# A change to a kernel

A Trainium2 kernel in raw Bass. Each change is traced through the code before it is run; then its result is given, and at the end why.

## The inputs

From the reference program:

~~~python
kernel_name = 'mk_gnn_preln_d4_gnn_r32_75fcd3'
~~~

The reference program's inputs, by name, type and shape:

~~~text
x: float32 [3125, 128]
src: int32 [100000]
dst: int32 [100000]
edge_type_16: int32 [100000]
edge_weight: float32 [100000]
L0_gnn_beta: float32 [1]
L0_gnn_eps: float32 [1]
L1_gnn_W1: float32 [128, 128]
L1_gnn_att_src1: float32 [4, 32]
L1_gnn_att_dst1: float32 [4, 32]
L1_gnn_b1: float32 [128]
L1_gnn_W2: float32 [128, 128]
L1_gnn_att_src2: float32 [4, 32]
L1_gnn_att_dst2: float32 [4, 32]
L1_gnn_b2: float32 [128]
L2_gnn_W: float32 [3, 128, 128]
L2_gnn_b: float32 [3, 128]
L2_gnn_gamma: float32 [3, 128]
L2_gnn_beta: float32 [3, 128]
L3_gnn_rel_weights: float32 [16, 128, 128]
L3_gnn_w_lin: float32 [128, 128]
L3_gnn_b_lin: float32 [128]
~~~

## The kernel

This version passes the check below. Parts that the changes do not touch are left out, as marked.

~~~python
from contextlib import ExitStack, contextmanager
import concourse.bass as bass
from concourse import mybir
FP32 = mybir.dt.float32
I32 = mybir.dt.int32
BF16 = mybir.dt.bfloat16
ALU = mybir.AluOpType
ACT = mybir.ActivationFunctionType
AX = mybir.AxisListType
P = 128
N_NODES, D = 3125, 128
N_EDGES = 100000
NT = -(-N_NODES // P)
NPAD = NT * P
LAST_ROWS = N_NODES - (NT - 1) * P
NC_ = -(-N_EDGES // P)
FULL_CHUNKS = N_EDGES // P
TAIL = N_EDGES - FULL_CHUNKS * P
CB = -(-NC_ // P)
NPAIRS = NC_ + NT - 1
G = 4
R = 4
U = R * G
B = 8
BITS = 12
BIT = 2.0 ** 50
ITERS = -(-NPAIRS // U)
NPP = CB * P
NPAIRS_PAD = ITERS * U
HEADS, HC = 4, 32
GROW = D + HEADS
GROW3 = GROW + 3 * HEADS
L0_ROW = D + 2
N_RELS = 16
EPS = 1e-5
# ... lines 36 to 41 stand in the diff
    def __call__(self, ins):
        self.n += 1
        ins.then_inc(self.sem, 1)
        self.eng.wait_ge(self.sem, self.base + self.n)
@contextmanager
def phase(nc):
    sems = []
    with ExitStack() as ctx:
        def give_back():
            for s in sems:
                nc.sync.sem_clear(s)
                nc.release_semaphore(s)
        ctx.callback(give_back)
        def sb(name, shape, dt=FP32):
            return ctx.enter_context(nc.sbuf_tensor(f"{name}_{nc.next_id()}", shape, dt))
        def ps(name, shape, dt=FP32):
            return ctx.enter_context(nc.psum_tensor(f"{name}_{nc.next_id()}", shape, dt))
        def sem(name, for_pool_dma=False):
            s = nc.alloc_semaphore(f"{name}_{nc.next_id()}")
            if not for_pool_dma:
                sems.append(s)
            return s
        yield sb, ps, sem, (lambda: ctx.enter_context(nc.Block()))
def bc(ap, n):
    return ap.unsqueeze(len(ap.shape)).to_broadcast([*ap.shape, n])
def mid(ap, n):
    return ap.unsqueeze(1).to_broadcast([ap.shape[0], n, ap.shape[1]])
def at(i, n=1):
    return bass.ds(i, n)
FETCH_BLOCK = 256
def loop(eng, n):
    eng.addr_align(FETCH_BLOCK)
    return eng.Fori(0, n)
def setup(nc, a, m):
    with phase(nc) as (sb, ps, sem, block_):
        raw = [sb(f"raw{k}", [P, CB, P], I32) for k in range(3)]
        w_raw = sb("w_raw", [P, CB, P])
        rec = sb("rec", [P, CB, 4, P])
# ... lines 80 to 88 left out
        below = sb("below", [P, NC_ - 1])
# ... lines 90 to 96 left out
        tile_all_i, tile_all = sb("tile_all_i", [P, NPP], I32), sb("tile_all", [P, NPP])
        tile_first = sb("tile_first", [1, NPP])
        last_pair, last_pair_i = sb("last_pair", [P, 1]), sb("last_pair_i", [P, 1], I32)
        hi_i = sb("hi_i", [P, NPP], I32)
        psum = ps("tp", [P, 2, 4, P])
        made, loaded, ends_in, cleared = sem("made"), sem("loaded"), sem("ends_in"), sem("cleared")
        keyed, spread, coded = sem("keyed"), sem("spread"), sem("coded")
        chunks_known, recs_in, pairs_in = sem("chunks_known"), sem("recs_in", True), sem("pairs_in")
        rec_ready, tile_ready, tile_out, row_in = sem("rec_ready"), sem("tile_ready"), sem("tile_out"), sem("row_in")
        word = sb("word", [1, 1 + NPP // G])
        ends_known, rows_spread = sem("ends_known"), sem("rows_spread")
        stored, local, turned, taken, d_, b_in = sem("stored"), sem("local"), sem("turned"), sem("taken"), sem("d"), sem("b_in")
        block = block_()
# ... lines 110 to 160 left out
        def _(dve):
# ... lines 162 to 211 left out
            for b in range(CB):
                last = v.tensor_scalar(rec_pair[:, b, P:2 * P], rec_pair[:, b, P:2 * P], tile_128[:, b:b + 1], None, ALU.subtract)
                step(last)
            v.nop().then_inc(local, 1)
            for b in range(CB):
                dve.wait_ge(turned, 2 * b + 1)
                q = psum[:, 0, :, :]
                cols = slice(b * P, b * P + P)
# ... lines 220 to 223 left out
                v.tensor_scalar(m.ev_pair[:, cols], q[:, 2, :], m.beta[:, 0:1], None, ALU.mult).then_inc(taken, 1)
                dve.wait_ge(turned, 2 * b + 2)
                step(v.tensor_copy(m.src_col[:, cols], psum[:, 1, 0, :]))
                v.tensor_copy(m.ev_col[:, cols], psum[:, 1, 1, :]).then_inc(taken, 1)
# ... lines 228 to 232 left out
        def _(pe):
            pe.wait_ge(local, 1)
            pe.wait_ge(rec_ready, 1)
            for b in range(CB):
                if b:
                    pe.wait_ge(taken, 2 * b - 1)
                for k in range(4):
                    last = nc.tensor.transpose(psum[:, 0, k, :], rec_pair[:, b, k * P:(k + 1) * P], m.ident[:, :])
                last.then_inc(turned, 1)
                if b:
                    pe.wait_ge(taken, 2 * b)
                nc.tensor.transpose(psum[:, 1, 0, :], rec[:, b, 0, :], m.ident[:, :])
                nc.tensor.transpose(psum[:, 1, 1, :], ev[:, b, :], m.ident[:, :]).then_inc(turned, 1)
def source_softmax(nc, m):
    blocks = -(-NC_ // B)
# ... lines 248 to 250 left out
    with phase(nc) as (sb, ps, sem, block_):
# ... lines 252 to 254 left out
        unit = sb("unit", [P, 1])
        onehot = sb("onehot", [P, 2, B, P])
        same = sb("same", [P, 2, B, P], BF16)
        mx, below, ex, mates, per_mate, share = (sb(n, [P, 2, B]) for n in ("mx", "below", "ex", "mates", "per_mate", "share"))
        hi1 = sb("hi1", [P, 2, B, NT])
        moved = sb("moved", [P, 2, B, 3 * NT])
        chunk_max = sb("chunk_max", [P, B, NT])
        block_max, new_max, block_sum = sb("block_max", [P, NT]), sb("new_max", [P, NT]), sb("block_sum", [P, NT])
        gap, shrink = sb("gap", [P, B + 1, NT]), sb("shrink", [P, B + 1, NT])
        scaled = sb("scaled", [P, B, NT])
        alike = ps("alike", [P, 2, B, P])
        psum = ps("node", [P, 2, B, P])
# ... lines 267 to 274 stand in the diff
                for tile in (left[b], right[b]):
                    sp.dma_start(tile[1:, :], m.bits_dram[:, at(blk * (B * P), B * P)]).then_inc(bits_in[b], 16)
                sp.dma_start(values[b][:, :], m.values_dram[:, at(blk * (B * P), B * P)]).then_inc(bits_in[b], 16)
            load(0, 0)
            load(1, 1)
            sp.wait_ge(laid, 1)
            load(2, 0)
            with loop(sp, blocks // 2) as i:
                for b in range(2):
                    blk = i * 2 + b
                    sp.wait_ge(laid, blk + 2)
                    sp.nop(nofuse=True)
                    load(blk + 3, 1 - b)
        @block.vector
        def _(dve):
# ... lines 290 to 296 left out
            v.memset(m.seg_max[:, :], -BIG).then_inc(d_, 1)
            def place(n, b):
                v.tensor_tensor(onehot[:, b, :, :], mid(m.iota[:, :], B), bc(m.lo_col[:, at(n * B, B)], P), ALU.is_equal)
            def begin(n, b):
                cols = at(n * B, B)
                v.tensor_tensor(hi1[:, b, :, :], mid(m.iota[:, 0:NT], B), bc(m.hi_col[:, cols], NT), ALU.is_equal)
                dve.wait_ge(laid, n + 1)
                v.tensor_reduce(mx[:, b, :], alike[:, b, :, :], AX.X, ALU.max).then_inc(peaked, 1)
                dve.wait_ge(peaked, n + 1)
                v.tensor_tensor(below[:, b, :], m.ev_col[:, cols], mx[:, b, :], ALU.subtract).then_inc(gap1, 1)
            def complete(n, b):
# ... lines 308 to 311 left out
                v.tensor_tensor(share[:, b, :], mx[:, b, :], per_mate[:, b, :], ALU.mult).then_inc(shared, 1)
                v.tensor_tensor(moved[:, b, :, 0:NT], hi1[:, b, :, :], bc(ex[:, b, :], NT), ALU.mult)
                dve.wait_ge(shared, n * 2 + 2)
                v.tensor_tensor(moved[:, b, :, NT:W2], hi1[:, b, :, :], bc(share[:, b, :], NT), ALU.mult).then_inc(ready, 1)
# ... lines 316 to 320 left out
            with loop(dve, blocks // 2) as i:
                for b in range(2):
# ... lines 323 to 333 left out
                    v.tensor_tensor(gap[:, B, :], m.seg_max[:, :], new_max[:, :], ALU.subtract).then_inc(gap2, 1)
# ... lines 335 to 343 left out
        def _(act):
            def weigh(n, b):
# ... lines 346 to 349 left out
                nc.scalar.activation(ex[:, b, :], below[:, b, :], ACT.Exp).then_inc(exp1, 1)
# ... lines 351 to 361 left out
        def _(pe):
            def lay(b, loads):
                pe.wait_ge(bits_in[b], loads)
                for half in range(2):
                    cols = slice(half * 512, (half + 1) * 512)
                    out = alike[:, b, half * 4:half * 4 + 4, :].rearrange("p u e -> p (u e)")
                    nc.tensor.matmul(out, ones3[:, :], values[b][:, cols], start=True, stop=False, skip_group_check=True)
                    for u in range(half * 4, half * 4 + 4):
                        c = slice(u * P, (u + 1) * P)
                        last = nc.tensor.matmul(alike[:, b, u, :], left[b][:, c], right[b][:, c], start=False, stop=True, skip_group_check=True)
                last.then_inc(laid, 1)
            def move(n, b):
                pe.wait_ge(ready, n + 1)
                for u in range(B):
                    last = nc.tensor.matmul(psum[:, b, u, 0:3 * NT], onehot[:, b, u, :], moved[:, b, u, :], start=True, stop=True)
                last.then_inc(summed, 1)
# ... lines 378 to 381 left out
            lay(0, 96)
            move(0, 0)
            with loop(pe, blocks // 2) as i:
                for b in range(2):
                    blk = i * 2 + b
# ... lines 387 to 392 stand in the diff
        sq = sb("sq", [P, NT, D])
        d_, var_ready, root = sem("d"), sem("var_ready"), sem("root")
        block = block_()
        @block.vector
        def _(dve):
            v = nc.vector
            step = Chain(dve, d_)
            step(v.tensor_reduce(total[:, :], m.x[:, :, :], AX.X, ALU.add))
            step(v.tensor_scalar(total[:, :], total[:, :], 1.0 / D, None, ALU.mult))
            step(v.tensor_tensor(out[:, :, 0:D], m.x[:, :, :], bc(total[:, :], D), ALU.subtract))
            step(v.tensor_tensor(sq[:, :, :], out[:, :, 0:D], out[:, :, 0:D], ALU.mult))
            step(v.tensor_reduce(var[:, :], sq[:, :, :], AX.X, ALU.add))
            v.tensor_scalar(var[:, :], var[:, :], 1.0 / D, EPS, ALU.mult, ALU.add).then_inc(var_ready, 1)
            dve.wait_ge(root, 1)
# ... lines 407 to 410 left out
        def _(act):
            act.wait_ge(var_ready, 1)
            nc.scalar.activation(var[:, :], var[:, :], ACT.Sqrt).then_inc(root, 1)
def l0_table(nc, m):
    with phase(nc) as (sb, ps, sem, block_):
        sq, rows = sb("sq", [P, NT, D]), sb("rows", [P, NT, L0_ROW])
        norm, den = sb("norm", [P, NT]), sb("den", [P, NT])
        d_, n2, root, ready, out = sem("d"), sem("n2"), sem("root"), sem("ready"), sem("out")
        block = block_()
        @block.vector
        def _(dve):
# ... lines 422 to 427 left out
            dve.wait_ge(root, 1)
# ... lines 429 to 432 left out
            v.tensor_tensor(rows[:, :, 0:D], m.h[:, :, :], bc(den[:, :], D), ALU.mult).then_inc(ready, 1)
        @block.scalar
        def _(act):
            act.wait_ge(n2, 1)
            nc.scalar.activation(norm[:, :], norm[:, :], ACT.Sqrt).then_inc(root, 1)
        @block.sync
        def _(sp):
            sp.wait_ge(ready, 1)
            sp.dma_start(m.l0_dram.rearrange("(t p) w -> p t w", p=P), rows[:, :, :]).then_inc(out, 16)
            sp.wait_ge(out, 16)
# ... lines 443 to 447 left out
    for gi in range(ITERS * R):
# ... lines 449 to 454 left out
def edge_sum(nc, m, table, index=None, weight=None, mode="plain"):
    with phase(nc) as (sb, ps, sem, block_):
# ... lines 457 to 466 left out
        total = ps("total", [P, 8 * 512])
# ... lines 468 to 471 left out
        cleared, placed, termed, weighed, hot, summed, scaled_up, closed, d_ = (sem(n) for n in (
            "cleared", "placed", "termed", "weighed", "hot", "summed", "scaled_up", "closed", "d"))
        block = block_()
        if gathers:
            @block.gpsimd
            def _(pool):
                fetch_groups(nc, pool, index, table, ring, fetched, summed if mode == "plain" else scaled_up)
        else:
            @block.sync
            def _(sp):
                with loop(sp, ITERS) as i:
                    for g in range(R):
                        sp.wait_ge(scaled_up, i * R + g + 1)
                        sp.nop(nofuse=True)
                        sp.dma_start(ring[:, g * G:(g + 1) * G, :],
                                     table[at((i * R + g) * (G * P), G * P), :].rearrange("(u p) w -> p u w", p=P)).then_inc(fetched[g], 16)
# ... lines 488 to 599 left out
        row_no, hit, which = sb("row_no", [P, G, HEADS]), sb("hit", [P, G, HEADS]), sb("which", [P, G, HEADS])
# ... lines 601 to 605 left out
        upto = sb("upto", [P, HEADS, NPAIRS_PAD])
        spread = ps("spread", [P, 2, 2, HEADS * P])
# ... lines 608 to 610 left out
        ring_free, placed, hot, spr, red, noted, flip, turned, made, counted, d_ = (
            sem(n) for n in ("ring_free", "placed", "hot", "spr", "red", "noted", "flip", "turned", "made", "counted", "d"))
        block = block_()
        @block.gpsimd
        def _(pool):
            nc.gpsimd.iota(row_no[:, :, :], [[-NTERM, G], [-1, HEADS]], 0, 1, allow_small_or_imprecise_dtypes=True).then_inc(counted, 1)
            fetch_groups(nc, pool, m.src_pair, m.gat_dram, ring, fetched, ring_free)
# ... lines 618 to 722 left out
def gat_expand(nc, m):
    with phase(nc) as (sb, ps, sem, block_):
        W = 2 * HEADS
# ... lines 726 to 732 left out
        placed, hot, flip, turn, expd, noted, made, d_ = (sem(n) for n in ("placed", "hot", "flip", "turn", "expd", "noted", "made", "d"))
        block = block_()
# ... lines 735 to 796 left out
        psum = ps("flip", [P, 2, 4, P])
        flipped, taken = sem("flipped"), sem("taken")
        block = block_()
        groups = [range(t, min(t + 4, NT)) for t in range(0, NT, 4)]
        @block.tensor
        def _(pe):
            for g, tiles in enumerate(groups):
                if g >= 2:
                    pe.wait_ge(taken, g - 1)
                for k, t in enumerate(tiles):
                    last = nc.tensor.transpose(psum[:, g % 2, k, :], src[:, t, 0:D], m.ident[:, :])
                last.then_inc(flipped, 1)
        @block.scalar
        def _(act):
            for g, tiles in enumerate(groups):
                act.wait_ge(flipped, g + 1)
                n = len(tiles)
                nc.scalar.activation(dst[:, tiles[0] * P:(tiles[0] + n) * P].rearrange("p (k e) -> p k e", k=n),
                                     psum[:, g % 2, 0:n, :], ACT.Copy).then_inc(taken, 1)
def project(nc, m, weight, out, scale=None):
    with phase(nc) as (sb, ps, sem, block_):
        w = sb("w", [P, D])
        psum = ps("proj", [P, 4, 512])
        w_in, done, taken = sem("w_in"), sem("done"), sem("taken")
        block = block_()
        @block.sync
        def _(sp):
            sp.dma_start(w[:, :], weight).then_inc(w_in, 16)
        @block.tensor
        def _(pe):
            pe.wait_ge(w_in, 16)
            for t in range(NT):
                if t >= 4:
                    pe.wait_ge(taken, t - 3)
                nc.tensor.matmul(psum[:, t % 4, 0:D], m.hT[:, t * P:(t + 1) * P], w[:, :], start=True, stop=True).then_inc(done, 1)
        @block.scalar
        def _(act):
            for t in range(NT):
                act.wait_ge(done, t + 1)
                kw = {} if scale is None else {"scale": scale[:, t:t + 1]}
                nc.scalar.activation(out[:, t, 0:D], psum[:, t % 4, 0:D], ACT.Copy, **kw).then_inc(taken, 1)
def store_table(nc, table, rows):
    with phase(nc) as (sb, ps, sem, block_):
        out = sem("out")
        block = block_()
        @block.sync
        def _(sp):
            sp.dma_start(table.rearrange("(t p) w -> p t w", p=P), rows).then_inc(out, 16)
            sp.wait_ge(out, 16)
# ... lines 846 to 850 left out
        d_, ready, root = sem("d"), sem("ready"), sem("root")
        block = block_()
# ... lines 853 to 869 left out
        def _(act):
            act.wait_ge(ready, 1)
            nc.scalar.activation(safe[:, :], safe[:, :], ACT.Sqrt).then_inc(root, 1)
def gat_layer(nc, m, weight, att_src, att_dst, bias):
    flip_nodes(nc, m, m.h, m.hT)
    rows = m.acc2
    with phase(nc) as (sb0, ps0, sem0, block0):
        hw = sb0("hw", [P, NT, D])
        project(nc, m, weight, hw)
        with phase(nc) as (sb, ps, sem, block_):
            att = [sb(f"att{k}", [P, D]) for k in range(2)]
            prod = sb("prod", [P, NT, D])
            parts = sb("parts", [P, NT, 3, HEADS], BF16)
            rest, back = sb("rest", [P, NT, HEADS]), sb("back", [P, NT, HEADS])
            att_in, d_ = sem("att_in"), sem("d")
            block = block_()
            @block.sync
            def _(sp):
                for k, v in enumerate((att_src, att_dst)):
                    sp.dma_start(att[k][:, :], row_of(v.rearrange("h c -> (h c)"))).then_inc(att_in, 16)
# ... lines 890 to 904 left out
    with phase(nc) as (sb, ps, sem, block_):
        tmp, own = sb("tmp", [P, NT, HEADS]), sb("own", [P, NT, HEADS])
        d_, ready, exped = sem("d"), sem("ready"), sem("exped")
        block = block_()
# ... lines 909 to 919 left out
        def _(act):
            act.wait_ge(ready, 1)
            nc.scalar.activation(m.own[:, :, :], own[:, :, :], ACT.Exp).then_inc(exped, 1)
    gat_expand(nc, m)
    with nc.sbuf_tensor(f"ex_parts_{nc.next_id()}", [P, NPAIRS_PAD, 3 * HEADS], BF16) as m.ex_parts:
        with phase(nc) as (sb, ps, sem, block_):
            d_, ready, exped = sem("d"), sem("ready"), sem("exped")
# ... lines 927 to 932 left out
            def _(dve):
# ... lines 934 to 938 left out
                v.tensor_scalar(exp_, exp_, 0.0, None, ALU.min).then_inc(ready, 1)
# ... lines 940 to 947 left out
            def _(act):
                act.wait_ge(ready, 1)
                nc.scalar.activation(exp_, exp_, ACT.Exp).then_inc(exped, 1)
        edge_sum(nc, m, m.rows_dram, mode="heads")
    with phase(nc) as (sb, ps, sem, block_):
        b_row, neg = sb("b_row", [P, D]), sb("neg", [P, NT, D])
        b_in, d_, ready, exped = sem("b_in"), sem("d"), sem("ready"), sem("exped")
        block = block_()
        @block.sync
        def _(sp):
            sp.dma_start(b_row[:, :], row_of(bias)).then_inc(b_in, 16)
        @block.vector
        def _(dve):
# ... lines 961 to 965 left out
            for h in range(HEADS):
                cols = slice(h * HC, (h + 1) * HC)
# ... lines 968 to 971 left out
            step(v.tensor_tensor(m.h[:, :, :], m.h[:, :, :], mid(b_row[:, :], NT), ALU.add))
            v.tensor_scalar(neg[:, :, :], m.h[:, :, :], 0.0, None, ALU.min).then_inc(ready, 1)
# ... lines 974 to 977 left out
        def _(act):
            act.wait_ge(ready, 1)
            nc.scalar.activation(neg[:, :, :], neg[:, :, :], ACT.Exp).then_inc(exped, 1)
def add_to_x(nc, m, src):
    with phase(nc) as (sb, ps, sem, block_):
        block = block_()
# ... lines 984 to 1017 stand in the diff
                step(v.scalar_tensor_tensor(m.lastT[:, :], m.hT[:, :], par[:, 0:1], m.lastT[:, :], ALU.add, ALU.add))
            for k, (s, e) in enumerate(pieces):
                step(v.bn_stats(stats[:, k, :], m.lastT[:, s:e]))
            step(v.bn_aggr(mv[:, :], stats[:, :, :].rearrange("p k s -> p (k s)")))
            v.tensor_scalar(scale[:, :], mv[:, 1:2], EPS, None, ALU.add).then_inc(var_ready, 1)
            dve.wait_ge(root, 1)
            step(v.reciprocal(scale[:, :], scale[:, :]))
# ... lines 1025 to 1034 stand in the diff
        rows = sb("rows", [P, 2, N_RELS, D])
        psum = ps("rel", [P, 2, 4, 512])
        w_in, done, taken = sem("w_in"), sem("done"), sem("taken")
        out = [sem("out0"), sem("out1")]
        block = block_()
        table = m.rel_dram.rearrange("(r t p) f -> t p r f", r=N_RELS, p=P)
        @block.sync
        def _(sp):
            sp.dma_start(w[:, :, :], rel_weights.rearrange("r i h -> i r h")).then_inc(w_in, 16)
            for t in range(NT):
                sp.wait_ge(taken, 4 * (t + 1))
                sp.dma_start(table[t], rows[:, t % 2, :, :]).then_inc(out[t % 2], 16)
            for k in range(2):
                sp.wait_ge(out[k], 16 * ((NT + 1 - k) // 2))
        @block.tensor
        def _(pe):
            pe.wait_ge(w_in, 16)
            for t in range(NT):
                for g in range(4):
                    if t >= 2:
                        pe.wait_ge(taken, 4 * (t - 2) + g + 1)
                    nc.tensor.matmul(psum[:, t % 2, g, :], m.hT[:, t * P:(t + 1) * P],
                                     w[:, 4 * g:4 * g + 4, :].rearrange("p r f -> p (r f)"), start=True, stop=True).then_inc(done, 1)
        @block.scalar
        def _(act):
            for t in range(NT):
                if t >= 2:
                    act.wait_ge(out[t % 2], 16 * (t // 2))
                for g in range(4):
                    act.wait_ge(done, 4 * t + g + 1)
                    nc.scalar.activation(rows[:, t % 2, 4 * g:4 * g + 4, :].rearrange("p r f -> p (r f)"),
                                         psum[:, t % 2, g, :], ACT.Copy).then_inc(taken, 1)
def rgcn_finish(nc, m, b_lin, out_dram):
    with phase(nc) as (sb, ps, sem, block_):
        b_row = sb("b_row", [P, D])
        b_in, d_, ready, tanhed, final, out = (sem(n) for n in ("b_in", "d", "ready", "tanhed", "final", "out"))
        block = block_()
        @block.sync
        def _(sp):
            sp.dma_start(b_row[:, :], row_of(b_lin)).then_inc(b_in, 16)
            sp.wait_ge(final, 1)
            sp.dma_start(out_dram[0:(NT - 1) * P, :].rearrange("(t p) f -> p t f", p=P), m.x[:, 0:NT - 1, :]).then_inc(out, 16)
            sp.dma_start(out_dram[(NT - 1) * P:, :], m.x[0:LAST_ROWS, NT - 1, :]).then_inc(out, 16)
            sp.wait_ge(out, 32)
        @block.vector
        def _(dve):
# ... lines 1081 to 1085 left out
            v.tensor_tensor(m.acc[:, :, 0:D], m.acc[:, :, 0:D], mid(b_row[:, :], NT), ALU.add).then_inc(ready, 1)
            dve.wait_ge(tanhed, 1)
            v.tensor_tensor(m.x[:, :, :], m.x[:, :, :], m.acc[:, :, 0:D], ALU.add).then_inc(final, 1)
        @block.scalar
        def _(act):
            act.wait_ge(ready, 1)
            nc.scalar.activation(m.acc[:, :, 0:D], m.acc[:, :, 0:D], ACT.Tanh).then_inc(tanhed, 1)
class Memory:
    pass
def gnn_kernel(nc, a, out_dram, stop=99):
    m = Memory()
    with ExitStack() as ctx:
        def sb(name, shape, dt=FP32):
            return ctx.enter_context(nc.sbuf_tensor(name, shape, dt))
        m.iota, m.ident = sb("iota", [P, P]), sb("ident", [P, P])
        m.pcol = sb("pcol", [P, 1])
        m.beta, m.eps1 = sb("beta", [P, 1]), sb("eps1", [P, 1])
        m.x, m.h = sb("x", [P, NT, D]), sb("h", [P, NT, D])
        m.acc, m.acc2 = sb("acc", [P, NT, GROW]), sb("acc2", [P, NT, GROW3])
        m.dinv, m.cnt_inv = sb("dinv", [P, NT]), sb("cnt_inv", [P, NT])
        m.src_pair, m.rel_pair = sb("src_pair", [P, NPP], I32), sb("rel_pair", [P, NPP], I32)
        m.loc_pair, m.w1 = sb("loc_pair", [P, NPP]), sb("w1", [P, NPP, 2])
        m.tile_row = sb("tile_row", [1, NPP], I32)
        m.fresh = sb("fresh", [P, NPP])
        m.end_row = sb("end_row", [1, P], I32)
        m.word_row = sb("word_row", [1, 1 + NPP // G], I32)
        def dram(name, shape, dt=FP32):
            return nc.dram_tensor(name, shape, dt, kind="Internal").ap()
        m.rec_dram = dram("rec_dram", [NPP, 4 * P])
# ... lines 1115 to 1121 stand in the diff
                return early.enter_context(nc.sbuf_tensor(name, shape, FP32))
            m.src_col, m.ev_col, m.hi_col, m.lo_col = (sb0(n, [P, NPP]) for n in ("src_col", "ev_col", "hi_col", "lo_col"))
# ... lines 1124 to 1134 stand in the diff
                def sb1(name, shape):
                    return middle.enter_context(nc.sbuf_tensor(name, shape, FP32))
                m.a_src, m.a_dst, m.top, m.own = (sb1(n, [P, NT, HEADS]) for n in ("a_src", "a_dst", "top", "own"))
                m.am = sb1("am", [P, NT, 2 * HEADS])
                m.as_pair, m.ex_pair = sb1("as_pair", [P, NPP * HEADS]), sb1("ex_pair", [P, NPP * HEADS])
                m.am_pair = sb1("am_pair", [P, (G + NPAIRS_PAD) * 2 * HEADS])
                layernorm_relu(nc, m, m.h)
                gat_layer(nc, m, a["L1_gnn_W1"], a["L1_gnn_att_src1"], a["L1_gnn_att_dst1"], a["L1_gnn_b1"])
                gat_layer(nc, m, a["L1_gnn_W2"], a["L1_gnn_att_src2"], a["L1_gnn_att_dst2"], a["L1_gnn_b2"])
                add_to_x(nc, m, m.h[:, :, :])
# ... lines 1145 to 1150 stand in the diff
                    gcn_layer(nc, m, l, a["L2_gnn_W"][l], a["L2_gnn_b"][l], a["L2_gnn_gamma"][l], a["L2_gnn_beta"][l])
                flip_nodes(nc, m, m.hT[:, :].rearrange("p (t n) -> p t n", t=NT), m.h[:, :, :].rearrange("p t f -> p (t f)"))
                add_to_x(nc, m, m.h[:, :, :])
        layernorm_relu(nc, m, m.h)
        flip_nodes(nc, m, m.h, m.hT)
        rgcn_table(nc, m, a["L3_gnn_rel_weights"])
        project(nc, m, a["L3_gnn_w_lin"], m.acc2)
        edge_sum(nc, m, m.rel_dram, index=m.rel_pair)
# ... lines 1159 to 1177 left out
~~~

## The check

Each version is built for the chip and then run in the instruction-level simulator with its race detector on. The run must end, and the outputs must be finite and agree with the reference within bounds. A version can fail by a data race, a semaphore race, a deadlock, NaN or inf, wrong values, a read of memory that it has not written, or a refusal by the build. The simulator fills memory that was never written with NaN and refuses most reads of bytes that still belong to an earlier tile.

## Change 1, to the kernel above

~~~diff
--- before.py
+++ after.py
@@ -36,6 +36,12 @@
 BIG = 2.0 ** 100
 PAD_NODE = NPAD - 1
 FAR = 1 << 20
+NCELLS = NT * NT
+NCH = -(-(NC_ + NCELLS) // P) * P
+BB = 8
+RING = 2 * BB
+SELECT = 20
+NOWHERE = 1 << 20
 class Chain:
     def __init__(self, eng, sem, base=0):
         self.eng, self.sem, self.n, self.base = eng, sem, 0, base
@@ -267,8 +273,12 @@
         bits_in = [sem("bits_in0"), sem("bits_in1")]
         made, laid, peaked, gap1, exp1, shared, ready, summed, gap2, exp2, d_ = (sem(n) for n in (
             "made", "laid", "peaked", "gap1", "exp1", "shared", "ready", "summed", "gap2", "exp2", "d"))
+        moved_on = [sem(f"moved_on{g}", True) for g in range(R)]
         block = block_()
         K = 9
+        @block.gpsimd
+        def _(pool):
+            sort_edges(nc, m, pool, moved_on)
         @block.sync
         def _(sp):
             def load(blk, b):
@@ -387,6 +397,285 @@
                     pe.wait_ge(exp1, blk + 2)
                     lay(1 - b, (i + b) * 48 + 96)
                     move(blk + 1, 1 - b)
+def cells(nc, m):
+    KB = NCH // P
+    with phase(nc) as (sb, ps, sem, block_):
+        tile_all_i, tile_all = sb("tile_all_i", [P, NPP], I32), sb("tile_all", [P, NPP])
+        tile_col_i, tile_col = sb("tile_col_i", [P, CB], I32), sb("tile_col", [P, CB])
+        later, later_b = sb("later", [P, P]), sb("later_b", [P, P], BF16)
+        ones, ones_b = sb("ones", [P, P]), sb("ones_b", [P, 1], BF16)
+        of_tile = sb("of_tile", [P, CB, NT], BF16)
+        tile_of = sb("tile_of", [P, NPP])
+        before = sb("before", [P, CB * (CB + 1) // 2, P], BF16)
+        hi_i, hi, inside, lo = sb("hi_i", [P, NPP], I32), sb("hi", [P, NPP]), sb("inside", [P, NPP]), sb("lo", [P, NPP])
+        strip = sb("strip", [P, NPP, NT], BF16)
+        counts = sb("counts", [P, CB, NT], BF16)
+        size, size_i, chunks, upto, base, base128 = (sb("size", [NT, NT]), sb("size_i", [NT, NT], I32), sb("chunks", [NT, NT]),
+                                                     sb("upto", [NT, NT]), sb("base", [NT, NT]), sb("base128", [NT, NT]))
+        spread_base = sb("spread_base", [NT, NT, NT])
+        first = sb("first", [P, CB, NT])
+        row = [r.rearrange("p t f -> p (t f)")[0:1, 0:P * NT] for r in (m.acc[:, :, :], m.acc2[:, :, :])]
+        prod = sb("prod", [P, 2, SELECT * NT])
+        slot, slot_i, chunk_of = tile_all, hi_i, lo
+        kcol = sb("kcol", [P, KB])
+        cell = sb("cell", [P, KB])
+        scratch = m.h[:, :, :].rearrange("p t f -> p (t f)")
+        cell_all, spare, below = scratch[:, 0:NCH], scratch[0:1, NCH:2 * NCH], scratch[:, 0:NCELLS]
+        empty = m.keep[:, 0:NCH * 3 // 4]
+        psum = ps("rank", [P, 8, 512])
+        tiles_in, numbered, split, totalled, counted, sized, summed, based, spread, offs, taken, ranked, select, d_ = (
+            sem(n) for n in ("tiles_in", "numbered", "split", "totalled", "counted", "sized", "summed", "based", "spread", "offs",
+                             "taken", "ranked", "select", "d"))
+        first_ready, first_out, cell_ready, cell_out, cells_in, blank, blanked = (
+            sem(n) for n in ("first_ready", "first_out", "cell_ready", "cell_out", "cells_in", "blank", "blanked"))
+        row_in = [sem("row_in0"), sem("row_in1")]
+        block = block_()
+        groups = [range(j, min(j + SELECT, P * b + P)) for b in range(CB) for j in range(P * b, P * b + P, SELECT)]
+        per_block = -(-P // SELECT)
+        @block.gpsimd
+        def _(pool):
+            nc.gpsimd.iota(spare.rearrange("p (k r) -> p k r", r=RING), [[0, NCH // RING], [1, RING]], NCELLS, 0,
+                           allow_small_or_imprecise_dtypes=True).then_inc(numbered, 1)
+            nc.gpsimd.iota(kcol[:, :], [[P, KB]], 0, 1, allow_small_or_imprecise_dtypes=True).then_inc(numbered, 1)
+            nc.gpsimd.memset(empty, 1000.0).then_inc(blank, 1)
+        @block.sync
+        def _(sp):
+            with nc.allow_non_contiguous_dma(reason="one number a pair"):
+                sp.dma_start(tile_col_i[:, :], m.tile_dram.rearrange("(b p) -> p b", p=P)).then_inc(tiles_in, 16)
+            sp.dma_start(tile_all_i[:, :], m.tile_dram.rearrange("(o j) -> o j", o=1).to_broadcast([P, NPP])).then_inc(tiles_in, 16)
+            sp.wait_ge(blank, 1)
+            for k in range(4):
+                sp.dma_start(m.cells_dram.rearrange("(q p k) c -> q p (k c)", q=4, p=P)[k], empty).then_inc(blanked, 16)
+            sp.wait_ge(first_ready, 1)
+            sp.dma_start(m.first_dram.rearrange("(b p) t -> p b t", p=P), first[:, :, :]).then_inc(first_out, 16)
+            sp.wait_ge(first_out, 16)
+            for b in range(CB):
+                if b >= 2:
+                    sp.wait_ge(ranked, per_block * (b - 1))
+                sp.dma_start(row[b % 2], m.first_dram[b * P:(b + 1) * P, :].rearrange("(o p) t -> o (p t)", o=1)).then_inc(row_in[b % 2], 16)
+            sp.wait_ge(cell_ready, 1)
+            with nc.allow_non_contiguous_dma(reason="one number a chunk"):
+                sp.dma_start(m.cell_dram.rearrange("(b p) -> p b", p=P), cell[:, :]).then_inc(cell_out, 16)
+            sp.wait_ge(cell_out, 16)
+            sp.dma_start(cell_all, m.cell_dram.rearrange("(o k) -> o k", o=1).to_broadcast([P, NCH])).then_inc(cells_in, 16)
+            sp.wait_ge(blanked, 64)
+        @block.vector
+        def _(dve):
+            v = nc.vector
+            step = Chain(dve, d_)
+            step(v.memset(ones[:, :], 1.0))
+            step(v.memset(ones_b[:, :], 1.0))
+            step(v.tensor_scalar(later[:, :], m.iota[:, :], m.pcol[:, 0:1], None, ALU.is_gt))
+            step(v.tensor_copy(later_b[:, :], later[:, :]))
+            step(v.tensor_scalar(hi_i[:, :], m.src_pair[:, :], 7, None, ALU.arith_shift_right))
+            step(v.tensor_copy(hi[:, :], hi_i[:, :]))
+            step(v.tensor_copy(lo[:, :], m.src_pair[:, :]))
+            step(v.scalar_tensor_tensor(m.rec[:, :, 0], hi[:, 0:NPAIRS_PAD], float(P), lo[:, 0:NPAIRS_PAD], ALU.mult, ALU.subtract))
+            step(v.tensor_copy(m.rec[:, :, 1], m.loc_pair[:, 0:NPAIRS_PAD]))
+            step(v.tensor_copy(m.rec[:, :, 2], m.w1[:, 0:NPAIRS_PAD, 0]))
+            step(v.tensor_scalar(inside[:, :], m.loc_pair[:, :], 0.0, None, ALU.is_ge))
+            step(v.scalar_tensor_tensor(inside[:, :], m.loc_pair[:, :], float(P), inside[:, :], ALU.is_lt, ALU.mult))
+            step(v.scalar_tensor_tensor(hi[:, :], hi[:, :], 1.0, inside[:, :], ALU.add, ALU.mult))
+            step(v.tensor_scalar(hi[:, :], hi[:, :], -1.0, None, ALU.add))
+            v.tensor_tensor(strip[:, :, :], mid(m.iota[:, 0:NT], NPP), bc(hi[:, :], NT), ALU.is_equal).then_inc(split, 1)
+            dve.wait_ge(tiles_in, 32)
+            step(v.tensor_copy(tile_col[:, :], tile_col_i[:, :]))
+            step(v.tensor_copy(tile_all[:, :], tile_all_i[:, :]))
+            for b in range(CB):
+                step(v.tensor_scalar(of_tile[:, b, :], m.iota[:, 0:NT], tile_col[:, b:b + 1], None, ALU.is_equal))
+            step(v.tensor_scalar(tile_of[:, :], tile_all[:, :], m.pcol[:, 0:1], None, ALU.is_equal))
+            for b in range(CB):
+                cols = slice(b * P, (b + 1) * P)
+                for c in range(b):
+                    step(v.tensor_scalar(before[:, b * (b + 1) // 2 + c, :], tile_all[:, cols], tile_col[:, c:c + 1], None, ALU.is_equal))
+                step(v.scalar_tensor_tensor(before[:, b * (b + 1) // 2 + b, :], tile_all[:, cols], tile_col[:, b:b + 1], later[:, :], ALU.is_equal, ALU.mult))
+            dve.wait_ge(totalled, 1)
+            v.tensor_copy(counts[:, :, :], psum[:, 0, 0:CB * NT].rearrange("p (b t) -> p b t", t=NT)).then_inc(counted, 1)
+            dve.wait_ge(sized, 1)
+            step(v.tensor_scalar(size[:, :], psum[0:NT, 1, 0:NT], float(P - 1), None, ALU.add))
+            step(v.tensor_copy(size_i[:, :], size[:, :]))
+            step(v.tensor_scalar(size_i[:, :], size_i[:, :], 7, None, ALU.arith_shift_right))
+            step(v.tensor_copy(chunks[:, :], size_i[:, :]))
+            step(v.tensor_scalar(chunks[:, :], chunks[:, :], 1.0, None, ALU.max))
+            v.tensor_tensor_scan(upto[:, :], ones[0:NT, 0:NT], chunks[:, :], 0.0, ALU.mult, ALU.add).then_inc(summed, 1)
+            dve.wait_ge(summed, 2)
+            step(v.tensor_tensor(base[:, :], upto[:, :], chunks[:, :], ALU.subtract))
+            step(v.tensor_tensor(base[:, :], base[:, :], psum[0:NT, 2, 0:1].to_broadcast([NT, NT]), ALU.add))
+            step(v.tensor_scalar(base128[:, :], base[:, :], float(P), None, ALU.mult))
+            v.tensor_tensor(spread_base[:, :, :], bc(m.ident[0:NT, 0:NT], NT), mid(base[:, :], NT), ALU.mult).then_inc(based, 1)
+            dve.wait_ge(offs, 1)
+            v.tensor_copy(first[:, :, :], psum[:, 3, 0:CB * NT].rearrange("p (b t) -> p b t", t=NT)).then_inc(first_ready, 1)
+            dve.wait_ge(numbered, 2)
+            dve.wait_ge(spread, 1)
+            pieces = psum[:, 4:6, :].rearrange("p b n -> p (b n)")[:, 0:NCELLS]
+            for b in range(KB):
+                step(v.tensor_scalar(below, pieces, kcol[:, b:b + 1], None, ALU.is_le, ALU.add, accum_out=cell[:, b:b + 1]))
+            v.tensor_scalar(cell[:, :], cell[:, :], -1.0, None, ALU.add).then_inc(cell_ready, 1)
+            for g, js in enumerate(groups):
+                cols, n = slice(js[0], js[-1] + 1), len(js)
+                dve.wait_ge(ranked, g + 1)
+                v.tensor_tensor(prod[:, g % 2, 0:n * NT], psum[:, 6 + g % 2, 0:n * NT],
+                                strip[:, cols, :].rearrange("p j t -> p (j t)"), ALU.mult).then_inc(taken, 1)
+                dve.wait_ge(taken, g + 1)
+                v.tensor_reduce(slot[:, cols], prod[:, g % 2, 0:n * NT].rearrange("p (j t) -> p j t", t=NT), AX.X, ALU.add).then_inc(select, 1)
+            dve.wait_ge(select, len(groups))
+            step(v.tensor_copy(slot_i[:, :], slot[:, :]))
+            step(v.tensor_copy(slot[:, :], slot_i[:, :]))
+            step(v.tensor_scalar(slot_i[:, :], slot_i[:, :], 7, None, ALU.arith_shift_right))
+            step(v.tensor_copy(chunk_of[:, :], slot_i[:, :]))
+            step(v.scalar_tensor_tensor(slot[:, :], chunk_of[:, :], -float(P), slot[:, :], ALU.mult, ALU.add))
+            step(v.scalar_tensor_tensor(slot[:, :], slot[:, :], float(NCH), chunk_of[:, :], ALU.mult, ALU.add))
+            step(v.tensor_scalar(slot[:, :], slot[:, :], -float(NOWHERE), None, ALU.add))
+            step(v.tensor_tensor(slot[:, :], slot[:, :], inside[:, :], ALU.mult))
+            step(v.tensor_scalar(slot[:, :], slot[:, :], float(NOWHERE), None, ALU.add))
+            step(v.tensor_copy(m.place[:, :], slot[:, 0:NPAIRS_PAD]))
+            dve.wait_ge(cells_in, 16)
+            dve.wait_ge(blanked, 64)
+            step(v.memset(m.keep[:, :], 0.0))
+            step(v.tensor_tensor(m.keep[:, 1:NCH], cell_all[:, 1:], cell_all[:, 0:NCH - 1], ALU.is_equal))
+            step(v.tensor_tensor(spare, spare, cell_all[0:1, :], ALU.subtract))
+            step(v.tensor_tensor(spare, spare, m.keep[0:1, 1:NCH + 1], ALU.mult))
+            step(v.tensor_tensor(spare, spare, cell_all[0:1, :], ALU.add))
+            step(v.tensor_copy(m.home_row[:, :], spare))
+        @block.tensor
+        def _(pe):
+            pe.wait_ge(split, 1)
+            for b in range(CB):
+                for t in range(NT):
+                    last = nc.tensor.matmul(psum[:, 0, b * NT + t:b * NT + t + 1], strip[:, b * P:(b + 1) * P, t], ones_b[:, :], start=True, stop=True)
+            last.then_inc(totalled, 1)
+            pe.wait_ge(counted, 1)
+            for b in range(CB):
+                last = nc.tensor.matmul(psum[0:NT, 1, 0:NT], of_tile[:, b, :], counts[:, b, :], start=b == 0, stop=b == CB - 1)
+            last.then_inc(sized, 1)
+            pe.wait_ge(summed, 1)
+            nc.tensor.matmul(psum[0:NT, 2, 0:1], later[0:NT, 0:NT], upto[:, NT - 1:NT], start=True, stop=True).then_inc(summed, 1)
+            pe.wait_ge(based, 1)
+            for b in range(CB):
+                out = psum[:, 3, b * NT:(b + 1) * NT]
+                for c in range(b + 1):
+                    nc.tensor.matmul(out, before[:, b * (b + 1) // 2 + c, :], counts[:, c, :], start=c == 0, stop=False)
+                last = nc.tensor.matmul(out, tile_of[0:NT, b * P:(b + 1) * P], base128[:, :], start=False, stop=True)
+            last.then_inc(offs, 1)
+            flat = spread_base[:, :, :].rearrange("p a b -> p (a b)")
+            nc.tensor.matmul(psum[:, 4, :], ones[0:NT, :], flat[:, 0:512], start=True, stop=True)
+            nc.tensor.matmul(psum[:, 5, 0:NCELLS - 512], ones[0:NT, :], flat[:, 512:], start=True, stop=True).then_inc(spread, 1)
+            for g, js in enumerate(groups):
+                b, n = g // per_block, len(js)
+                if g >= 2:
+                    pe.wait_ge(taken, g - 1)
+                out = psum[:, 6 + g % 2, 0:n * NT]
+                nc.tensor.matmul(out, later_b[:, :], strip[:, js[0]:js[-1] + 1, :].rearrange("p j t -> p (j t)"), start=True, stop=False)
+                pe.wait_ge(row_in[b % 2], 16 * (b // 2 + 1))
+                at0 = (js[0] - b * P) * NT
+                last = nc.tensor.matmul(out, ones[0:1, :], row[b % 2][:, at0:at0 + n * NT], start=False, stop=True).then_inc(ranked, 1)
+def sort_edges(nc, m, pool, moved):
+    for j in range(NPAIRS_PAD):
+        if j >= U:
+            pool.wait_ge(moved[j % R], 16 * (j // R - G + 1))
+        pool.indirect_dma_start(m.cells_dram[:, :], bass.IndirectOffsetOnAxis(ap=m.place[:, j:j + 1], axis=0), m.rec[:, j, :], None,
+                                bounds_check=P * NCH - 1, oob_is_err=False).then_inc(moved[j % R], 16)
+    for g in range(R):
+        pool.wait_ge(moved[g], 16 * (NPAIRS_PAD // R))
+def build_dense(nc, m):
+    TURNS = NCH // RING
+    with phase(nc) as (sb, ps, sem, block_):
+        rec = sb("rec", [P, NCH + RING, 3])
+        unit = sb("unit", [P, 1])
+        minus_lo = sb("minus_lo", [P, 2, BB])
+        place, keep = sb("place", [P, 2, BB, 2]), sb("keep", [P, 2, BB])
+        away = sb("away", [P, 2, BB, P])
+        from_, to = sb("from", [P, 2, BB, P]), sb("to", [P, 2, BB, P])
+        acc = sb("acc", [P, 2, BB, P])
+        psum = ps("cell", [P, 2, BB, P])
+        rec_in, ready, lo_in, apart, from_hot, placed, kept, to_hot, done, added = (
+            sem(n) for n in ("rec_in", "ready", "lo_in", "apart", "from_hot", "placed", "kept", "to_hot", "done", "added"))
+        out = [sem("out0"), sem("out1")]
+        block = block_()
+        @block.sync
+        def _(sp):
+            sp.dma_start(rec[:, 0:NCH, :], m.cells_dram.rearrange("(p k) c -> p k c", p=P)).then_inc(rec_in, 16)
+            sp.wait_ge(ready, 1)
+            with loop(sp, TURNS) as i:
+                for b in range(2):
+                    for u in range(BB):
+                        k = (i * 2 + b) * BB + u
+                        home = sp.value_load(m.home_row[0:1, at(k)], min_val=0, max_val=NCELLS + RING - 1)
+                        sp.wait_ge(added, k + 2 * BB + 2)
+                        sp.nop(nofuse=True)
+                        sp.dma_start(m.a_dram[at(home), :, :].rearrange("o s d -> s (o d)"), acc[:, b, u, :]).then_inc(out[b], 16)
+            for b in range(2):
+                sp.wait_ge(out[b], 16 * BB * (TURNS + 1))
+        @block.scalar
+        def _(act):
+            def mark(n, b):
+                nc.scalar.activation(minus_lo[:, b, :], rec[:, at(n * BB, BB), 0], ACT.Copy).then_inc(lo_in, 1)
+                act.wait_ge(lo_in, n + 1)
+                act.nop(nofuse=True)
+                for u in range(BB):
+                    last = nc.scalar.activation(away[:, b, u, :], m.iota[:, :], ACT.Square, bias=minus_lo[:, b, u:u + 1])
+                last.then_inc(apart, 1)
+                act.wait_ge(apart, n + 1)
+                act.nop(nofuse=True)
+                act.wait_ge(done, n + 1)
+                act.nop(nofuse=True)
+                nc.scalar.activation(from_[:, b, :, :], away[:, b, :, :], ACT.Relu, bias=unit[:, 0:1], scale=-1.0).then_inc(from_hot, 1)
+            act.wait_ge(ready, 1)
+            act.wait_ge(rec_in, 16)
+            mark(0, 0)
+            mark(1, 1)
+            with loop(act, TURNS) as i:
+                for b in range(2):
+                    mark(i * 2 + b + 2, b)
+        @block.vector
+        def _(dve):
+            v = nc.vector
+            def begin(n, b):
+                v.tensor_copy(place[:, b, :, :], rec[:, at(n * BB, BB), 1:3]).then_inc(placed, 1)
+            def hot(b, u):
+                return v.tensor_scalar(to[:, b, u, :], m.iota[:, :], place[:, b, u, 0:1], place[:, b, u, 1:2], ALU.is_equal, ALU.mult)
+            v.memset(unit[:, :], 1.0)
+            v.memset(acc[:, :, :, :], 0.0).then_inc(added, 1)
+            v.memset(rec[:, NCH:, :], 1000.0).then_inc(ready, 1)
+            v.sem_inc(added, 2 * BB)
+            v.sem_inc(done, 2)
+            for b in range(2):
+                v.sem_inc(out[b], 16 * BB)
+            dve.wait_ge(rec_in, 16)
+            for b in range(2):
+                begin(b, b)
+                dve.wait_ge(placed, b + 1)
+                for u in range(BB):
+                    last = hot(b, u)
+                last.then_inc(to_hot, 1)
+            with loop(dve, TURNS) as i:
+                for b in range(2):
+                    n = i * 2 + b
+                    v.tensor_copy(keep[:, b, :], m.keep[:, at(n * BB, BB)]).then_inc(kept, 1)
+                    begin(n + 2, b)
+                    dve.wait_ge(kept, n + 1)
+                    dve.wait_ge(placed, n + 3)
+                    dve.wait_ge(done, n + 3)
+                    dve.wait_ge(out[b], i * (16 * BB) + 16 * BB)
+                    for u in range(BB):
+                        last = hot(b, u)
+                        if u == BB - 1:
+                            last.then_inc(to_hot, 1)
+                        dve.wait_ge(added, n * BB + 2 * BB + u + 1)
+                        before = acc[:, b, u - 1, :] if u else acc[:, 1 - b, BB - 1, :]
+                        v.scalar_tensor_tensor(acc[:, b, u, :], before, keep[:, b, u:u + 1], psum[:, b, u, :], ALU.mult, ALU.add).then_inc(added, 1)
+        @block.tensor
+        def _(pe):
+            pe.wait_ge(ready, 1)
+            with loop(pe, TURNS) as i:
+                for b in range(2):
+                    n = i * 2 + b
+                    pe.wait_ge(from_hot, n + 1)
+                    pe.wait_ge(to_hot, n + 1)
+                    pe.wait_ge(added, n * BB + BB + 1)
+                    for u in range(BB):
+                        last = nc.tensor.matmul(psum[:, b, u, :], from_[:, b, u, :], to[:, b, u, :], start=True, stop=True)
+                    last.then_inc(done, 1)
 def layernorm_relu(nc, m, out):
     with phase(nc) as (sb, ps, sem, block_):
         total, var = sb("total", [P, NT]), sb("var", [P, NT])
@@ -984,34 +1273,81 @@
         @block.vector
         def _(dve):
             nc.vector.tensor_tensor(m.x[:, :, :], m.x[:, :, :], src, ALU.add)
-def gcn_layer(nc, m, l, weight, b, gamma, beta):
-    project(nc, m, weight, m.acc2, scale=m.dinv)
-    store_table(nc, m.gcn_dram[l], m.acc2[:, :, 0:D])
-    edge_sum(nc, m, m.gcn_dram[l], index=m.src_pair, weight=m.w1)
-    with phase(nc) as (sb, ps, sem, block_):
-        d_ = sem("d")
+def dinv_along(nc, m):
+    with phase(nc) as (sb, ps, sem, block_):
+        diag, ones = sb("diag", [P, NT, P]), sb("ones", [P, P])
+        psum = ps("along", [P, 7 * 512])
+        d_, ready, done = sem("d"), sem("ready"), sem("done")
         block = block_()
         @block.vector
         def _(dve):
-            nc.vector.tensor_tensor(m.acc[:, :, 0:D], m.acc[:, :, 0:D], bc(m.dinv[:, :], D), ALU.mult).then_inc(d_, 1)
-    flip_nodes(nc, m, m.acc, m.hT)
-    with phase(nc) as (sb, ps, sem, block_):
+            v = nc.vector
+            v.memset(ones[:, :], 1.0)
+            v.tensor_tensor(diag[:, :, :], mid(m.ident[:, :], NT), bc(m.dinv[:, :], P), ALU.mult).then_inc(ready, 1)
+            dve.wait_ge(done, 1)
+            v.tensor_copy(m.dinv_row[:, :], psum[:, 0:NPAD])
+        @block.tensor
+        def _(pe):
+            pe.wait_ge(ready, 1)
+            flat = diag[:, :, :].rearrange("p t d -> p (t d)")
+            for b in range(7):
+                cols = slice(b * 512, min(b * 512 + 512, NPAD))
+                last = nc.tensor.matmul(psum[:, cols], ones[:, :], flat[:, cols], start=True, stop=True)
+            last.then_inc(done, 1)
+STRIPS = 5
+def gcn_layer(nc, m, l, weight, b, gamma, beta):
+    with phase(nc) as (sb, ps, sem, block_):
+        w, xl = sb("w", [P, D]), sb("xl", [P, NT, D])
+        strip = sb("strip", [P, STRIPS, NT, P])
         par = sb("par", [P, 3])
         pieces = [(s, min(s + 512, N_NODES)) for s in range(0, N_NODES, 512)]
         stats, mv = sb("stats", [P, len(pieces), 6]), sb("mv", [P, 2])
         scale, shift = sb("scale", [P, 1]), sb("shift", [P, 1])
-        p_in, d_, var_ready, root = sem("p_in"), sem("d"), sem("var_ready"), sem("root")
-        block = block_()
+        total = ps("total", [P, 8 * 512])
+        w_in, p_in, done, taken, used, d_, var_ready, root = (
+            sem(n) for n in ("w_in", "p_in", "done", "taken", "used", "d", "var_ready", "root"))
+        strip_in = [sem(f"strip_in{k}") for k in range(STRIPS)]
+        block = block_()
+        blocks = [slice(k * 512, min(k * 512 + 512, NPAD)) for k in range(7)]
+        from_strip = m.a_dram[0:NCELLS, :, :].rearrange("(T t) s d -> t s T d", t=NT)
         @block.sync
         def _(sp):
+            sp.dma_start(w[:, :], weight).then_inc(w_in, 16)
             with nc.allow_non_contiguous_dma(reason="a number a partition"):
                 for k, v in enumerate((b, gamma, beta)):
                     sp.dma_start(par[:, k:k + 1], v.unsqueeze(1)).then_inc(p_in, 16)
+            for t in range(NT):
+                if t >= STRIPS:
+                    sp.wait_ge(used, t - STRIPS + 1)
+                sp.dma_start(strip[:, t % STRIPS, :, :], from_strip[t]).then_inc(strip_in[t % STRIPS], 16)
+        @block.tensor
+        def _(pe):
+            pe.wait_ge(w_in, 16)
+            for t in range(NT):
+                if t >= 4:
+                    pe.wait_ge(taken, t - 3)
+                nc.tensor.matmul(total[:, t % 4 * 512:t % 4 * 512 + D], m.hT[:, t * P:(t + 1) * P], w[:, :], start=True, stop=True).then_inc(done, 1)
+            pe.wait_ge(taken, NT)
+            for t in range(NT):
+                pe.wait_ge(strip_in[t % STRIPS], 16 * (t // STRIPS + 1))
+                into = strip[:, t % STRIPS, :, :].rearrange("p T d -> p (T d)")
+                for cols in blocks:
+                    last = nc.tensor.matmul(total[:, cols], xl[:, t, :], into[:, cols], start=t == 0, stop=t == NT - 1)
+                last.then_inc(used, 1)
+        @block.scalar
+        def _(act):
+            for t in range(NT):
+                act.wait_ge(done, t + 1)
+                nc.scalar.activation(xl[:, t, :], total[:, t % 4 * 512:t % 4 * 512 + D], ACT.Copy, scale=m.dinv[:, t:t + 1]).then_inc(taken, 1)
+            act.wait_ge(var_ready, 1)
+            nc.scalar.activation(scale[:, :], scale[:, :], ACT.Sqrt).then_inc(root, 1)
         @block.vector
         def _(dve):
             v = nc.vector
             step = Chain(dve, d_)
             dve.wait_ge(p_in, 48)
+            dve.wait_ge(used, NT)
+            step(v.tensor_tensor(m.hT[:, :], total[:, 0:NPAD], m.dinv_row[:, :], ALU.mult))
             if l == 0:
                 step(v.tensor_scalar(m.lastT[:, :], m.hT[:, :], par[:, 0:1], None, ALU.add))
             else:
@@ -1025,10 +1361,6 @@
             step(v.tensor_tensor(scale[:, :], scale[:, :], par[:, 1:2], ALU.mult))
             step(v.tensor_scalar(m.hT[:, :], m.lastT[:, :], mv[:, 0:1], scale[:, 0:1], ALU.subtract, ALU.mult))
             step(v.tensor_scalar(m.hT[:, :], m.hT[:, :], par[:, 2:3], 0.0, ALU.add, ALU.max))
-        @block.scalar
-        def _(act):
-            act.wait_ge(var_ready, 1)
-            nc.scalar.activation(scale[:, :], scale[:, :], ACT.Sqrt).then_inc(root, 1)
 def rgcn_table(nc, m, rel_weights):
     with phase(nc) as (sb, ps, sem, block_):
         w = sb("w", [P, N_RELS, D])
@@ -1115,7 +1447,8 @@
         m.bits_dram, m.values_dram = dram("bits_dram", [BITS, NPP * P], BF16), dram("values_dram", [3, NPP * P], BF16)
         m.l0_dram, m.gat_dram = dram("l0_dram", [NPAD, L0_ROW]), dram("gat_dram", [NPAD, GROW3])
         m.rows_dram, m.rel_dram = dram("rows_dram", [NPAIRS_PAD * P, GROW]), dram("rel_dram", [N_RELS * NPAD, D])
-        m.gcn_dram = [dram(f"gcn_dram{l}", [NPAD, D]) for l in range(3)]
+        m.first_dram, m.cell_dram = dram("first_dram", [NPP, NT]), dram("cell_dram", [NCH])
+        m.cells_dram, m.a_dram = dram("cells_dram", [P * NCH, 3]), dram("a_dram", [NCELLS + RING, P, P])
         m.tile_dram, m.end_dram = dram("tile_dram", [NPP], I32), dram("end_dram", [P], I32)
         with ExitStack() as early:
             def sb0(name, shape):
@@ -1124,11 +1457,17 @@
             m.ev_pair = sb0("ev_pair", [P, NPP])
             m.seg_max, m.seg_sum = sb0("seg_max", [P, NT]), sb0("seg_sum", [P, NT])
             setup(nc, a, m)
+            m.rec = sb0("rec", [P, NPAIRS_PAD, 3])
+            m.place = early.enter_context(nc.sbuf_tensor("place", [P, NPAIRS_PAD], I32))
+            m.keep = sb0("keep", [P, NCH + RING])
+            m.home_row = early.enter_context(nc.sbuf_tensor("home_row", [1, NCH], I32))
+            cells(nc, m)
             source_softmax(nc, m)
             layernorm_relu(nc, m, m.h)
             l0_table(nc, m)
             edge_sum(nc, m, m.l0_dram, index=m.src_pair, mode="source")
             l0_finish(nc, m)
+            build_dense(nc, m)
         m.hT = sb("hT", [P, NPAD])
         if stop > 1:
             with ExitStack() as middle:
@@ -1145,6 +1484,8 @@
         if stop > 2:
             with ExitStack() as late:
                 m.lastT = late.enter_context(nc.sbuf_tensor("lastT", [P, NPAD], FP32))
+                m.dinv_row = late.enter_context(nc.sbuf_tensor("dinv_row", [P, NPAD], FP32))
+                dinv_along(nc, m)
                 layernorm_relu(nc, m, m.h)
                 flip_nodes(nc, m, m.h, m.hT)
                 for l in range(3):
~~~

### Trace

1. Hunks in order.
- Constants: NC_=782, NT=25, CB=7, NPP=896, NPAIRS_PAD=816, NCELLS=625, NCH=1408, KB=11, RING=16.
- `source_softmax`: adds the `moved_on` semaphores (R=4) and a gpsimd program, `sort_edges`.
- New `cells` (all 8 PSUM banks; scratch in `m.h`, `m.acc`, `m.acc2`, `m.keep`), `sort_edges`, and `build_dense` (4 banks).
- `dinv_along` added. `gcn_layer` rewritten over `a_dram` strips, with 8 banks. Its act block moves up.
- New DRAM tensors replace `gcn_dram`. New early tiles are `rec`, `place`, `keep`, `home_row`. `dinv_row` is added late.

2. Is there space in `cells`?
- Globals: iota/ident 1024, x/h 25600, acc 13200, acc2 14400, src/rel 7168, loc/w1 10752, tile_row and fresh 7168, small ones about 1624. Sum 80936.
- Early: 5×3584+200 = 18120; rec 9792, place 3264, keep 5696, home_row 5632. Sum 42504.
- Phase: tile_all pair 7168, tile_col 56, later 768, ones 514, of_tile and counts 700, tile_of 3584, before 7168, hi..lo 14336, strip 44800, small matrices 600, spread_base 2500, first 700, prod 4000, kcol/cell 88. Sum 86982.
- Total 210422, plus about 500 if padded to 32 bytes. The Trainium skill's SBUF page gives 224 KiB less 16 KiB scratch, which is 212992. It fits by about 2 KB.
- `gcn_layer`: 80936+12800+25600+64000+12800+512 is about 197000, which fits.

3. `cells` ranks.
- `strip` marks the source tile, with -1 for edges outside. `totalled` leads to `counts` (at most 128, exact in BF16). `size[T,t]` comes from `of_tile`.
- `chunks` is at least 1 per cell, and 100000/128+625 is at most 1406, so NCH=1408 holds.
- `upto` is a scan. `later[0:NT,0:NT]` gives the exclusive row prefix, and `summed` reaches 2 only after both producers.
- Groups: 7 per block, 49 in all, at most 500 columns each. At g=2 PE waits `taken` 1, so bank 6 is free. At g=48 it waits 47.
- Row DMA b=2 waits `ranked` 7, which is the end of block 0. Only one row DMA per `row_in` is in flight. These close.

4. Does the aliasing in `cells` collide?
- `below` and `cell_all` share `m.h`. The DMA into `cell_all` follows `cell_ready`, which follows the last `below` step. `spare` sits at 1408:2816 of 3200.
- `empty` occupies `m.keep`. `dve.wait_ge(blanked, 64)` precedes the memset of `m.keep`.
- `slot` reuses `tile_all` after `before` and `tile_of` are built. Closed.

5. Destinations.
- `place` = (slot mod 128)·1408 + chunk. Outsiders get 1048576, above the bound 180223, so they are skipped.
- `keep[k]` says that chunk k continues its cell. `home_row` sends non-final chunks to 625+(k mod 16). Every cell has a final chunk, so `a_dram[0:NCELLS]` is fully written. Unused rows of `cells_dram` hold 1000.0, which makes both one-hots zero.

6. `build_dense`, by hand.
- `added` starts at 1+16=17 and `done` at 2.
- PE n=0 waits `added` 9, after `ready`. DVE n=0 waits `done` 3, so block 0 is finished; then `added` 17+u. SP k=0 waits 18.
- Middle trip n=2: PE waits 25, which is 17+8, so block 0 has been consumed. Bank pairs {0,1} and {2,3} alternate.
- Last trip n=175: `begin(177)` reads rec 1416:1424, inside NCH+RING.
- ACT's last mark waits `done` 178 = 2+176.
- DVE's `out[b]` wait, 128(i+1), covers every store issued before on that semaphore, so reusing `acc` and ring slot k+16 is safe. The `sem_inc` seeds precede the increments that depend on them: PE cannot begin without `from_hot`, which needs `done`. Closed.

7. `gcn_layer` and `dinv_along`.
- PE waits `taken` NT before the accumulators reuse banks 0 to 3. Seven groups sit in separate banks.
- Strip t=5 waits `used` 1, and each `strip_in` has one DMA in flight.
- DVE waits `used` NT before reading `total` and overwriting `m.hT`.
- The removed act block's `var_ready`/`root` handshake survives in the new one. `dinv_row` is written in its own phase before use.
- Where `m.w1` is filled is left out; nothing printed contradicts its being ready after setup.

8. `sort_edges`, run by hand. The line is `pool.wait_ge(moved[j % R], 16 * (j // R - G + 1))`, with `.then_inc(moved[j % R], 16)`.
- j=0..15 issue with no wait, so `moved[0]` receives 16 each from j=0, 4, 8 and 12, all possibly in flight.
- At j=16 the wait is for 16 on `moved[0]`. Pending increments total 64. Is it certain that j=0 supplies those 16? The Trainium skill's DMA page says the SDMA engines finish independently, and that with two DMAs sharing one semaphore a later one's early engine completions can fill the count. It asks for one semaphore per slot in flight.
- j=20 waits 32 on `moved[0]`, with DMAs 4, 8, 12 and 16 possibly outstanding. The last, j=815, waits 16·200 on `moved[3]`, with 204 the final total.
- Nothing else on gpsimd orders j=0 before j=4: same-queue issue order is not completion order.

9. Does that wait protect data? Destinations are distinct rows, and sources `m.rec[:, j, :]` are never rewritten. The tail waits for 16·204 on each semaphore, the full total, so `build_dense` reads finished rows. No data race or wrong value follows. The wait itself, however, can be met by different increments, unlike every other DMA wait printed here: `strip_in`, `row_in`, `out` and `bits_in` each wait for everything issued so far.

10. Weighing. Space, ranks, ring reuse and PSUM alternation close. The one open place is the throttle of `sort_edges`, met first at j=16. A semaphore race is the forecast. The doubt is that the wait is only a throttle, and a checker that treats completions on the gpsimd queue as ordered would let the version pass.

Verdict before the run: it fails with a semaphore race (chance of passing: 46 in 100).

### Result

The version failed with a semaphore race.

~~~text
SemaphoreRace: Pool (I-1579) waits for semaphore $158 moved_on0_1522 >= 16, which can be met by Pool (I-1531) (incremented it to 16) and also by Pool (I-1567) (incremented it to 64): on hardware the wait may pass after either.
~~~

## Trying a fix

Step 8 of the trace found this fault. At j=16 `sort_edges` waits for 16 on `moved[0]`, the message's `moved_on0_1522`, with the DMAs j=0, 4, 8 and 12 unordered: 64 pending. Each wait must count everything already issued on its semaphore; four semaphores then suffice.

~~~diff
--- before.py
+++ after.py
@@ -572,6 +572,6 @@
 def sort_edges(nc, m, pool, moved):
     for j in range(NPAIRS_PAD):
-        if j >= U:
-            pool.wait_ge(moved[j % R], 16 * (j // R - G + 1))
+        if j >= R:
+            pool.wait_ge(moved[j % R], 16 * (j // R))
         pool.indirect_dma_start(m.cells_dram[:, :], bass.IndirectOffsetOnAxis(ap=m.place[:, j:j + 1], axis=0), m.rec[:, j, :], None,
                                 bounds_check=P * NCH - 1, oob_is_err=False).then_inc(moved[j % R], 16)
~~~

Before DMA j, exactly j // R DMAs have been issued on `moved[j % R]`, so 16 * (j // R) needs all of them, and later increments are ordered after the wait. At most R=4 scatters stay outstanding instead of 16. The tail total remains 16·204, and no semaphore or SBUF is added. The risk is a fault hidden behind this one, in `build_dense` with its seeded counts or in `gcn_layer`; both closed when recounted by hand. Chance of passing: 82 in 100.

The patched version passed the check.

The run confirms that waiting for everything already issued on the scatter's own semaphore cures the race, and that no second fault showed in the check; the patched version was not run on a chip. It gives up overlap: each scatter waits for the one four places earlier, where the change set out to let about 16 be outstanding. The tail already took the full total and needed no mending.

## Why change 1 failed

The rule is that a wait on a semaphore shared by several DMAs must count every increment on it, except those ordered after the wait or after the increments that the wait counts. The Trainium skill's DMA page gives the ground: the engines finish independently, so a later DMA can fill an earlier one's count. Before the change there was no `sort_edges`, so nothing protected these lines.

On a chip the wait can indeed pass early, but the printed code ties no data to it: no printed line rewrites `m.rec`, and the tail waits for the full total. Whether looser throttling could overfill the descriptor rings is not run.

The trace in hindsight. Step 8 decided it and holds. Recounted, the last throttle wait of the failing version is 16·(203−3) = 16·200 against a total of 16·204; in the patched version it is 16·203, all that was issued on `moved[3]` before j=815. Step 10's doubt, that completions on the gpsimd queue might count as ordered, is settled for a wait like this one, which counts only part of the increments in flight on its semaphore: there the checker does not order them. Step 9's finding that only the throttle is affected stands on printed lines. The filling of `m.w1` in step 7 rested on left-out lines, as it said.

To carry over. When DMAs are throttled by a shared semaphore, compare each wait's value with the sum of all increments already issued on it. Where the value is below that sum and the increments left out are not ordered after those counted, the value names no particular DMA. Make such a wait take the whole sum, or order the left-out increments after the counted ones, or give each slot in flight a semaphore of its own.
